# A change to a kernel

A Trainium2 kernel in Tile for eight cores. Each change is traced through the code before it is run; then its result is given, and at the end why.

## The reference

~~~python
import numpy as np
import jax
import jax.numpy as jnp
def _softmax(x, axis=-1):
    return jax.nn.softmax(x, axis=axis)
def _gelu(x):
    return jax.nn.gelu(x, approximate=True)
def _silu(x):
    return jax.nn.silu(x)
def _sigmoid(x):
    return jax.nn.sigmoid(x)
def _layernorm(x, axis=-1, eps=1e-05):
    m = jnp.mean(x, axis=axis, keepdims=True)
    v = jnp.var(x, axis=axis, keepdims=True)
    return (x - m) / jnp.sqrt(v + eps)
def _scatter_add(tgt, idx, src, axis=0):
    return tgt.at[idx].add(src)
def _segment_sum(src, seg, n):
    return jax.ops.segment_sum(src, seg, n)
kernel_name = 'mk_recurrent_d1_jaxref_r8_281d79'
def setup_float32(seed: int=0):
    np.random.seed(seed)
    _w = jnp.asarray
    def _L0_attn_setup():
        import math
        import jax, jax.numpy as jnp
        import numpy as np
        E = 128
        H = 16
        DH = E // H
        R = 8
        ALPHA = 16
        LORA_S = ALPHA / R
        def build_slopes(h):
            start = 2 ** (-2 ** (-(math.log2(h) - 3)))
            return jnp.asarray([start * start ** i for i in range(h)], dtype=jnp.float32)
        def _lora(x, W, A, Bm):
            return x @ W.T + x @ Bm.T @ A.T * LORA_S
        key = jax.random.key(0)
        ks = jax.random.split(key, 12)
        B, T = (2, 256)
        x = jax.random.normal(ks[0], (B, T, E), dtype=jnp.float32)
        def lin(k):
            return jax.random.normal(k, (E, E), dtype=jnp.float32) / math.sqrt(E)
        inp = {'x': x, 'Wq': lin(ks[1]), 'Aq': jax.random.normal(ks[2], (E, R)) * 0.01, 'Bq': jax.random.normal(ks[3], (R, E)) * 0.01, 'Wk': lin(ks[4]), 'Ak': jax.random.normal(ks[5], (E, R)) * 0.01, 'Bk': jax.random.normal(ks[6], (R, E)) * 0.01, 'Wv': lin(ks[7]), 'Av': jax.random.normal(ks[8], (E, R)) * 0.01, 'Bv': jax.random.normal(ks[9], (R, E)) * 0.01, 'Wp': lin(ks[10])}
        return inp
    _L0_attn_in = _L0_attn_setup()
    def _L0_ffn_setup():
        import jax, jax.numpy as jnp
        import numpy as np
        E, D, H = (8, 128, 512)
        B, S = (4, 512)
        TEMPERATURE = 1.0
        key = jax.random.key(0)
        ks = jax.random.split(key, 7)
        sc = 0.02
        return {'x': jax.random.normal(ks[0], (B, S, D), dtype=jnp.float32), 'W1': jax.random.normal(ks[1], (E, D, H), dtype=jnp.float32) * sc, 'b1': jax.random.normal(ks[2], (E, H), dtype=jnp.float32) * sc, 'W2': jax.random.normal(ks[3], (E, H, D), dtype=jnp.float32) * sc, 'b2': jax.random.normal(ks[4], (E, D), dtype=jnp.float32) * sc, 'Wr': jax.random.normal(ks[5], (D, E), dtype=jnp.float32) * sc, 'br': jax.random.normal(ks[6], (E,), dtype=jnp.float32) * sc}
    _L0_ffn_in = _L0_ffn_setup()
    _d = {'L0_attn_x': _L0_attn_in['x'], 'L0_attn_Wq': _L0_attn_in['Wq'], 'L0_attn_Aq': _L0_attn_in['Aq'], 'L0_attn_Bq': _L0_attn_in['Bq'], 'L0_attn_Wk': _L0_attn_in['Wk'], 'L0_attn_Ak': _L0_attn_in['Ak'], 'L0_attn_Bk': _L0_attn_in['Bk'], 'L0_attn_Wv': _L0_attn_in['Wv'], 'L0_attn_Av': _L0_attn_in['Av'], 'L0_attn_Bv': _L0_attn_in['Bv'], 'L0_attn_Wp': _L0_attn_in['Wp'], 'L0_ffn_W1': _L0_ffn_in['W1'], 'L0_ffn_b1': _L0_ffn_in['b1'], 'L0_ffn_W2': _L0_ffn_in['W2'], 'L0_ffn_b2': _L0_ffn_in['b2'], 'L0_ffn_Wr': _L0_ffn_in['Wr'], 'L0_ffn_br': _L0_ffn_in['br']}
    _x0 = _d['L0_attn_x']
    _d['L0_attn_x'] = jax.random.normal(jax.random.fold_in(jax.random.key(0), 1), (16, 256, 128), dtype=_x0.dtype)
    del _x0
    return _d
def reference_float32(L0_attn_x, L0_attn_Wq, L0_attn_Aq, L0_attn_Bq, L0_attn_Wk, L0_attn_Ak, L0_attn_Bk, L0_attn_Wv, L0_attn_Av, L0_attn_Bv, L0_attn_Wp, L0_ffn_W1, L0_ffn_b1, L0_ffn_W2, L0_ffn_b2, L0_ffn_Wr, L0_ffn_br):
    def _L0_attn_ref(x, Wq, Aq, Bq, Wk, Ak, Bk, Wv, Av, Bv, Wp):
        import math
        import jax, jax.numpy as jnp
        import numpy as np
        E = 128
        H = 16
        DH = E // H
        R = 8
        ALPHA = 16
        LORA_S = ALPHA / R
        def build_slopes(h):
            start = 2 ** (-2 ** (-(math.log2(h) - 3)))
            return jnp.asarray([start * start ** i for i in range(h)], dtype=jnp.float32)
        def _lora(x, W, A, Bm):
            return x @ W.T + x @ Bm.T @ A.T * LORA_S
        B, T, _ = x.shape
        slopes = build_slopes(H)
        q = _lora(x, Wq, Aq, Bq).reshape(B, T, H, DH).transpose(0, 2, 1, 3)
        k = _lora(x, Wk, Ak, Bk).reshape(B, T, H, DH).transpose(0, 2, 1, 3)
        v = _lora(x, Wv, Av, Bv).reshape(B, T, H, DH).transpose(0, 2, 1, 3)
        s = jnp.einsum('bhqd,bhkd->bhqk', q, k) / math.sqrt(DH)
        i = jnp.arange(T, dtype=jnp.float32)[:, None]
        j = jnp.arange(T, dtype=jnp.float32)[None, :]
        alibi = slopes[:, None, None] * (i - j)
        mask = jnp.triu(jnp.full((T, T), -jnp.inf, dtype=jnp.float32), 1)
        s = s + alibi[None] + mask
        p = jax.nn.softmax(s, axis=-1)
        o = jnp.einsum('bhqk,bhkd->bhqd', p, v).transpose(0, 2, 1, 3).reshape(B, T, E)
        return o @ Wp.T
    def _L0_ffn_ref(x, W1, b1, W2, b2, Wr, br):
        import jax, jax.numpy as jnp
        import numpy as np
        E, D, H = (8, 128, 512)
        B, S = (4, 512)
        TEMPERATURE = 1.0
        routing_logits = (x @ Wr + br) / TEMPERATURE
        routing_probs = jax.nn.softmax(routing_logits, axis=-1)
        indices = jnp.argmax(routing_probs, axis=-1)
        out = jnp.zeros_like(x)
        num_experts = W1.shape[0]
        for i in range(num_experts):
            mask = (indices == i).astype(x.dtype)[..., None]
            xi = x * mask
            h = jax.nn.relu(xi @ W1[i] + b1[i])
            out = out + (h @ W2[i] + b2[i])
        return out
    x = L0_attn_x
    xn = _layernorm(x, axis=-1)
    s = _L0_attn_ref(xn, L0_attn_Wq, L0_attn_Aq, L0_attn_Bq, L0_attn_Wk, L0_attn_Ak, L0_attn_Bk, L0_attn_Wv, L0_attn_Av, L0_attn_Bv, L0_attn_Wp)
    g = _silu(_L0_ffn_ref(xn, L0_ffn_W1, L0_ffn_b1, L0_ffn_W2, L0_ffn_b2, L0_ffn_Wr, L0_ffn_br))
    x = x + s * g
    return x
_drawn_inputs = setup_float32
def setup_float32(seed=0):
    import zlib
    import numpy as np
    out = dict(_drawn_inputs(seed))
    spreads = {}
    factors = {'L0_attn_Wq': 4.934,
     'L0_attn_Aq': 8.0,
     'L0_attn_Bq': 8.0,
     'L0_attn_Wk': 4.923,
     'L0_attn_Ak': 8.0,
     'L0_attn_Bk': 8.0,
     'L0_attn_Wv': 3.215,
     'L0_attn_Av': 8.0,
     'L0_attn_Bv': 8.0,
     'L0_attn_Wp': 3.233,
     'L0_ffn_W1': 5.006,
     'L0_ffn_b1': 8.0,
     'L0_ffn_W2': 4.081,
     'L0_ffn_b2': 5.131,
     'L0_ffn_Wr': 4.564,
     'L0_ffn_br': 8.0}
    for name, (base, spread) in spreads.items():
        noise = np.random.default_rng([zlib.crc32(name.encode()), seed]).standard_normal(out[name].shape)
        drawn = base * np.exp(spread * noise) if base else spread * noise
        out[name] = jnp.asarray(drawn.astype(out[name].dtype))
    for name, factor in factors.items():
        out[name] = (out[name] * factor).astype(out[name].dtype)
    return out
def setup_inputs():
    return {k: jnp.asarray(v).astype(jnp.bfloat16) for k, v in setup_float32(0).items()}
def reference(**inputs):
    out = reference_float32(**{k: v.astype(jnp.float32) for k, v in inputs.items()})
    return jax.tree.map(lambda v: v.astype(jnp.bfloat16), out)
~~~

## The kernel

This version passes the check below. Lines that stand in the diff are not repeated here, as marked.

~~~python
import numpy as np
import ml_dtypes
import concourse.bass as bass
import concourse.tile as tile
# ... lines 5 to 25 stand in the diff
    psel = np.zeros((128, 512))
    for g in range(4):
        for r in range(4):
            for d in range(8):
# ... lines 30 to 59 stand in the diff
        tc.psum_pool(name="pa", bufs=2) as pa,
        tc.psum_pool(name="pf", bufs=2) as pf,
        tc.psum_pool(name="py", bufs=1) as py,
        tc.psum_pool(name="pm", bufs=1) as pm,
# ... lines 64 to 178 stand in the diff
        nc.tensor.matmul(prl[:, 4], ones[:], wr[:], start=True, stop=True)
# ... lines 180 to 199 stand in the diff
        for c in range(4):
            nc.tensor.matmul(
                pidx[:, c // 2, c % 2], _bc(idx[:, c : c + 1], 1, 128), ident, start=True, stop=True
            )
        idxb = s.tile([128, 2, 256], BF, name="idxb")
# ... lines 205 to 352 stand in the diff
                            inc += bin(get_dma_mask_from_physical(ph, phys0)).count("1")
                        cc.wait_entry_barrier(synchronizes=[every[:]])
                        cc.wait_inc(cc.sems[b], inc, acquire=[every[:]])
                    else:
# ... lines 357 to 363 stand in the diff
                            routing_id=pa0.rid,
                            dma_engine_mask=get_dma_mask_from_physical(me, phys0),
                        )
        nc.sync.dma_start(out=orow[:, 0:2], in_=res[:].rearrange("p b c d -> p b (c d)"))
        ev = every[:].rearrange("p r b f -> p (r b) f")
        nc.sync.dma_start(out=orow[:, 2:9], in_=ev[:, 0:7])
        nc.scalar.dma_start(out=orow[:, 9:16], in_=ev[:, 7:14])
~~~

## The check

Each version is built for the chip and then run in the instruction-level simulator with its race detector on. The run must end, and the outputs must be finite and agree with the reference within bounds. A version can fail by a data race, a semaphore race, a deadlock, NaN or inf, wrong values, a read of memory that it has not written, or a refusal by the build. The simulator fills memory that was never written with NaN and refuses most reads of bytes that still belong to an earlier tile. Tile gives a tile its slot at its first write; tiles of one tag take their slots in the order in which the code first writes them, while other ready work may be reordered; a deadlock over slots is found when the kernel is built.

## Change 1, to the kernel above

~~~diff
--- before.py
+++ after.py
@@ -5,21 +5,20 @@
 from concourse import mybir
 from concourse.libnrt import PhysicalAddress, get_dma_mask_from_physical, logical_to_physical_core_id
 BF = mybir.dt.bfloat16
+F16 = mybir.dt.float16
 F32 = mybir.dt.float32
-FR = mybir.dt.float32r
 ACTF = mybir.ActivationFunctionType
 OP = mybir.AluOpType
 AX = mybir.AxisListType
 NEG = -1.0e30
+MROW = 11
+MSC = 64.0
 def input_shard_spec():
     return {"L0_attn_x": (("core_a", "core_b", "hbm"), None, None)}
 def _bc(ap, axis, n):
     shape = list(ap.shape)
     shape[axis] = n
     return ap.broadcast_to(shape)
-def _round_bits(v, bits):
-    m, e = np.frexp(v)
-    return np.ldexp(np.round(m * 2.0**bits) / 2.0**bits, e)
 def _consts():
     ident = np.eye(128)
     mask = np.where(np.arange(128)[None, :] > np.arange(128)[:, None], NEG, 0.0)
@@ -30,30 +29,29 @@
                 psel[(4 * g + r) * 8 + d, g * 128 + 32 * r + d] = 1.0
     jt = np.zeros((128, 256))
     for p in range(128):
-        if p % 32 in (8, 9):
+        if p % 32 in (8, 9, 10):
             jt[p] = np.arange(256)
-    sel = np.zeros((128, 8))
-    for p in range(128):
-        if p % 32 < 8:
-            sel[p, p % 32] = 1.0
-    cb = np.concatenate([ident, mask, psel, jt, sel, mask.T], axis=1).astype(ml_dtypes.bfloat16)
+        if p % 32 == MROW:
+            jt[p] = MSC
     start = 2.0 ** (-(2.0 ** (-(4 - 3))))
     slopes = [np.float32(start * start**i) for i in range(16)]
     al = np.zeros((128, 4), np.float32)
     for g in range(4):
         for r in range(4):
-            s = float(slopes[4 * g + r])
-            hi = _round_bits(s, 11)
-            al[32 * r + 8, g] = -hi
-            al[32 * r + 9, g] = -(s - hi)
-    return cb, al
+            s = np.float32(slopes[4 * g + r])
+            for k in range(3):
+                part = np.float32(s.astype(ml_dtypes.bfloat16))
+                al[32 * r + 8 + k, g] = -part
+                s = np.float32(s - part)
+    rank = np.tile(8.0 - np.arange(8), (128, 1))
+    return np.concatenate([ident, mask, mask, mask.T, mask.T, psel, jt, al, rank], axis=1).astype(ml_dtypes.bfloat16)
 def kernel(tc, ins, outs):
     nc = tc.nc
     x_d = ins["L0_attn_x"]
     out = outs[0]
-    cb_np, al_np = _consts()
+    cb_np = _consts()
     cb_d = nc.inline_tensor(cb_np, name="cb")
-    al_d = nc.inline_tensor(al_np, name="al")
+    NCB = cb_np.shape[1]
     with (
         tc.sbuf_pool(name="s", bufs=1) as s,
         tc.sbuf_pool(name="w", bufs=2) as w,
@@ -64,115 +62,124 @@
     ):
         x = s.tile([128, 2, 2, 128], BF, name="x")
         nc.sync.dma_start(out=x[:], in_=x_d[:, :, :].rearrange("b (p c) d -> p b c d", c=2))
-        cb = s.tile([128, 1160], BF, name="cb")
+        cb = s.tile([128, NCB], BF, name="cb")
         nc.scalar.dma_start(out=cb[:], in_=cb_d[:, :])
-        wq = {}
-        eng = {"q": nc.sync, "k": nc.scalar, "v": nc.sync, "p": nc.scalar}
-        for n in "qkvp":
-            wq[n] = s.tile([128, 128], BF, name="w" + n)
-            eng[n].dma_start(out=wq[n][:], in_=ins["L0_attn_W" + n][:, :])
-        la, lb = {}, {}
-        for n in "qkv":
-            la[n] = s.tile([128, 8], BF, name="la" + n)
-            nc.gpsimd.dma_start(out=la[n][:], in_=ins["L0_attn_A" + n][:, :])
-            lb[n] = s.tile([8, 128], BF, name="lb" + n)
-            nc.gpsimd.dma_start(out=lb[n][:], in_=ins["L0_attn_B" + n][:, :])
-        al = s.tile([128, 4], F32, name="al")
-        nc.gpsimd.dma_start(out=al[:], in_=al_d[:, :])
+        la = s.tile([128, 3, 32], BF, name="la")
+        nc.vector.memset(la[:], 0.0)
+        wqkv = s.tile([128, 3, 128], BF, name="wqkv")
+        wp = s.tile([128, 128], BF, name="wp")
+        lb = s.tile([128, 128], BF, name="lb")
+        aeng = [nc.sync, nc.scalar, nc.gpsimd]
+        beng = [nc.sync, nc.scalar, nc.gpsimd]
+        for i, n in enumerate("qkv"):
+            aeng[i].dma_start(out=la[:, i, 0:8], in_=ins["L0_attn_A" + n][:, :])
+            beng[i].dma_start(out=lb[32 * i : 32 * i + 8, :], in_=ins["L0_attn_B" + n][:, :])
+            (nc.sync, nc.scalar, nc.sync)[i].dma_start(out=wqkv[:, i], in_=ins["L0_attn_W" + n][:, :])
         wr = s.tile([128, 8], BF, name="wr")
         nc.gpsimd.dma_start(out=wr[:], in_=ins["L0_ffn_Wr"][:, :])
         br = s.tile([128, 8], BF, name="br")
         nc.gpsimd.dma_start(out=br[:], in_=_bc(ins["L0_ffn_br"][:].unsqueeze(0), 0, 128))
         b1 = s.tile([8, 512], BF, name="b1")
-        nc.gpsimd.dma_start(out=b1[:], in_=ins["L0_ffn_b1"][:, :])
+        nc.sync.dma_start(out=b1[:], in_=ins["L0_ffn_b1"][:, :])
         b2 = s.tile([8, 128], BF, name="b2")
-        nc.gpsimd.dma_start(out=b2[:], in_=ins["L0_ffn_b2"][:, :])
+        nc.scalar.dma_start(out=b2[:], in_=ins["L0_ffn_b2"][:, :])
         w1 = s.tile([128, 8, 512], BF, name="w1")
         w2 = s.tile([128, 8, 4, 128], BF, name="w2")
         for h in range(2):
             es = slice(4 * h, 4 * h + 4)
             nc.sync.dma_start(out=w1[:, es], in_=ins["L0_ffn_W1"][es].rearrange("e d h -> d e h"))
             nc.sync.dma_start(out=w2[:, es], in_=ins["L0_ffn_W2"][es].rearrange("e (p c) d -> p e c d", c=4))
+        nc.sync.dma_start(out=wp[:], in_=ins["L0_attn_Wp"][:, :])
         ident = cb[:, 0:128]
-        maskb = cb[:, 128:256]
-        psel = cb[:, 256:768]
-        jt = cb[:, 768:1024]
-        sel = cb[:, 1024:1032]
-        maskbT = cb[:, 1032:1160]
-        every = s.tile([128, 7, 2, 256], BF, name="every")
-        nc.gpsimd.memset(every[:], 0.0)
-        ones = s.tile([128, 128], BF, name="ones")
-        nc.gpsimd.memset(ones[:], 1.0)
-        identr = s.tile([128, 128], FR, name="identr")
-        nc.vector.tensor_copy(identr[:], ident)
+        mask2 = cb[:, 128:384].rearrange("p (n c) -> p n c", c=128)
+        maskT2 = cb[:, 384:640].rearrange("p (n c) -> p n c", c=128)
+        psel = cb[:, 640:1152]
+        jt = cb[:, 1152:1408]
+        alb = cb[:, 1408:1412]
+        rank = cb[:, 1412:1420]
+        tiny = s.tile([128, 4], F32, name="tiny")
+        mhalf = s.tile([128, 4], F32, name="mhalf")
+        wz = s.tile([128, 512], BF, name="wz")
+        nc.vector.memset(tiny[:], 1.0)
+        nc.vector.memset(wz[:], 0.0)
+        nc.gpsimd.memset(mhalf[:], -0.5)
+        tiny2 = s.tile([128, 4], F32, name="tiny2")
+        nc.gpsimd.tensor_tensor(tiny2[:], tiny[:], mhalf[:], OP.pow)
+        tiny3 = s.tile([128, 4], F32, name="tiny3")
+        nc.scalar.activation(tiny3[:], tiny[:], ACTF.Exp)
+        pz = py.tile([128, 512], F32, name="pz", tag="y")
+        for _ in range(8):
+            nc.tensor.matmul(pz[:], wz[:, 0:128], wz[:], start=True, stop=True)
+        al = s.tile([128, 4], F32, name="al")
+        nc.vector.tensor_copy(al[:], alb)
         st = s.tile([128, 4, 6], F32, name="st")
         mv = s.tile([128, 4, 2], F32, name="mv")
         rstd = s.tile([128, 4], F32, name="rstd")
-        xn = s.tile([128, 4, 128], FR, name="xn")
+        xn = s.tile([128, 4, 128], F16, name="xn")
         xc = x[:].rearrange("p b c d -> p (b c) d")
         for c in range(4):
             nc.vector.bn_stats(st[:, c], xc[:, c])
         for c in range(4):
             nc.vector.bn_aggr(mv[:, c], st[:, c])
         ve = s.tile([128, 4], F32, name="ve")
-        mhalf = s.tile([128, 4], F32, name="mhalf")
-        nc.gpsimd.memset(mhalf[:], -0.5)
         nc.vector.tensor_scalar(ve[:], mv[:, :, 1], 1e-5, None, OP.add)
         nc.gpsimd.tensor_tensor(rstd[:], ve[:], mhalf[:], OP.pow)
         for c in range(4):
             nc.vector.tensor_scalar(xn[:, c], xc[:, c], mv[:, c, 0:1], rstd[:, c : c + 1], OP.subtract, OP.mult)
         xT = s.tile([128, 4, 128], BF, name="xT")
-        pt = pm.tile([128, 4, 128], BF, name="pt", tag="m")
+        pt = pf.tile([128, 4, 128], BF, name="pt", tag="f")
         for c in range(4):
             nc.tensor.transpose(pt[:, c], xc[:, c], ident)
         nc.scalar.copy(xT[:], pt[:])
-        xnT = s.tile([128, 2, 256], FR, name="xnT")
-        xnTb = s.tile([128, 2, 256], BF, name="xnTb")
-        pt = pm.tile([128, 2, 2, 128], F32, name="pt", tag="m")
-        for c in range(4):
-            nc.tensor.matmul(pt[:, c // 2, c % 2], xn[:, c], identr[:], start=True, stop=True)
-        for b in range(2):
-            nc.scalar.copy(xnT[:, b].rearrange("d (p c) -> d p c", c=2), pt[:, b].rearrange("d c p -> d p c"))
-        nc.vector.tensor_copy(xnTb[:], xnT[:])
-        wT = {}
-        for n in "qkv":
-            cols = 128 if n == "v" else 512
-            rhs = ident if n == "v" else psel
-            ps = pf.tile([8, 512], F32, name="pla", tag="f")
-            nc.tensor.matmul(ps[:, :cols], la[n][:], rhs, start=True, stop=True)
-            lat = w.tile([8, 512], BF, name="lat")
-            nc.vector.tensor_scalar(lat[:, :cols], ps[:, :cols], 2.0, None, OP.mult)
-            ps = pf.tile([128, 512], F32, name="pw", tag="f")
-            nc.tensor.matmul(ps[:, :cols], wq[n][:], rhs, start=True, stop=False)
-            nc.tensor.matmul(ps[:, :cols], lb[n][:], lat[:, :cols], start=False, stop=True)
-            wT[n] = s.tile([128, cols], FR, name="wT" + n)
-            nc.scalar.activation(wT[n][:], ps[:, :cols], ACTF.Copy, scale=(1.0 / np.sqrt(8.0) if n == "q" else 1.0))
-        wpT = s.tile([128, 128], BF, name="wpT")
-        ps = pf.tile([128, 128], BF, name="pwp", tag="f")
-        nc.tensor.transpose(ps[:], wq["p"][:], ident)
-        nc.vector.tensor_scalar(wpT[:], ps[:], 0.5, None, OP.mult)
+        aT = s.tile([96, 128], BF, name="aT")
+        ps = pf.tile([96, 128], BF, name="paT", tag="f")
+        nc.tensor.transpose(ps[:], la[:].rearrange("p n r -> p (n r)"), ident)
+        nc.scalar.activation(aT[:], ps[:], ACTF.Copy, scale=2.0)
+        pab = pa.tile([128, 2, 512], F32, name="pab", tag="a")
+        pav = pm.tile([128, 128], F32, name="pav", tag="m")
+        for i in range(3):
+            dst = pab[:, i, 0:128] if i < 2 else pav[:]
+            nc.tensor.matmul(dst, aT[32 * i : 32 * i + 8, :], lb[32 * i : 32 * i + 8, :], start=True, stop=True)
+        we = s.tile([128, 3, 128], F16, name="we")
+        nc.vector.tensor_tensor(we[:, 0:2], pab[:, :, 0:128], wqkv[:, 0:2], OP.add)
+        nc.vector.tensor_tensor(we[:, 2], pav[:], wqkv[:, 2], OP.add)
+        xnT = s.tile([128, 2, 256], F16, name="xnT")
+        ptn = pm.tile([128, 2, 2, 128], F32, name="ptn", tag="m")
+        for c in range(4):
+            nc.tensor.matmul(ptn[:, c // 2, c % 2], xn[:, c], ident, start=True, stop=True)
+        pw = pa.tile([128, 2, 512], F32, name="pw", tag="a")
+        nc.tensor.matmul(pw[:, 0], we[:, 0], psel, start=True, stop=True)
+        nc.tensor.matmul(pw[:, 1], we[:, 1], psel, start=True, stop=True)
+        pwv = pf.tile([128, 128], F32, name="pwv", tag="f")
+        nc.tensor.matmul(pwv[:], we[:, 2], ident, start=True, stop=True)
+        wqT = s.tile([128, 512], F16, name="wqT")
+        wkT = s.tile([128, 512], F16, name="wkT")
+        wvT = s.tile([128, 128], F16, name="wvT")
+        nc.scalar.activation(wqT[:], pw[:, 0], ACTF.Copy, scale=1.0 / np.sqrt(8.0))
+        nc.scalar.copy(wkT[:], pw[:, 1])
+        nc.scalar.copy(wvT[:], pwv[:])
+        nc.scalar.copy(xnT[:, 0].rearrange("d (p c) -> d p c", c=2), ptn[:, 0].rearrange("d c p -> d p c"))
+        nc.vector.tensor_copy(xnT[:, 1].rearrange("d (p c) -> d p c", c=2), ptn[:, 1].rearrange("d c p -> d p c"))
         xnT2 = xnT[:].rearrange("d b t -> d (b t)")
         qT, kT = [], []
         for g in range(4):
-            ps = pf.tile([128, 512], F32, name="pq", tag="f")
-            nc.tensor.matmul(ps[:], wT["q"][:, g * 128 : g * 128 + 128], xnT2, start=True, stop=True)
-            qg = s.tile([128, 2, 256], FR, name=f"qT{g}")
-            nc.scalar.activation(qg[:].rearrange("p b t -> p (b t)"), ps[:], ACTF.Identity, bias=al[:, g : g + 1])
+            ps = pa.tile([128, 2, 512], F32, name="pqk", tag="a")
+            nc.tensor.matmul(ps[:, 0], wqT[:, g * 128 : g * 128 + 128], xnT2, start=True, stop=True)
+            nc.tensor.matmul(ps[:, 1], wkT[:, g * 128 : g * 128 + 128], xnT2, start=True, stop=True)
+            qg = s.tile([128, 2, 256], F16, name=f"qT{g}")
+            nc.scalar.activation(qg[:].rearrange("p b t -> p (b t)"), ps[:, 0], ACTF.Identity, bias=al[:, g : g + 1])
+            kg = s.tile([128, 2, 256], F16, name=f"kT{g}")
+            nc.vector.tensor_tensor(
+                kg[:], ps[:, 1].rearrange("p (b t) -> p b t", b=2), _bc(jt.unsqueeze(1), 1, 2), OP.add
+            )
             qT.append(qg)
-            ps = pf.tile([128, 512], F32, name="pk", tag="f")
-            nc.tensor.matmul(ps[:], wT["k"][:, g * 128 : g * 128 + 128], xnT2, start=True, stop=True)
-            kg = s.tile([128, 2, 256], FR, name=f"kT{g}")
-            nc.vector.tensor_tensor(
-                kg[:], ps[:].rearrange("p (b t) -> p b t", b=2), _bc(jt.unsqueeze(1), 1, 2), OP.add
-            )
             kT.append(kg)
-        v1 = s.tile([128, 4, 16, 9], BF, name="v1")
-        nc.gpsimd.memset(v1[:], 1.0)
-        ps = pm.tile([128, 4, 128], F32, name="pv", tag="m")
-        for c in range(4):
-            nc.tensor.matmul(ps[:, c], xnT2[:, c * 128 : c * 128 + 128], wT["v"][:], start=True, stop=True)
-        for c in range(4):
-            nc.scalar.copy(v1[:, c, :, 0:8], ps[:, c].rearrange("p (h d) -> p h d", d=8))
+        ones = s.tile([128, 128], BF, name="ones")
+        nc.gpsimd.memset(ones[:], 1.0)
+        nm = [s.tile([128, 2, 4, 32], BF, name=f"nm{b}") for b in range(2)]
+        mT = [s.tile([128, 2, 128], F16, name=f"mT{i}") for i in range(4)]
+        for b in range(2):
+            nc.gpsimd.memset(nm[b][:], 0.0)
         prl = pm.tile([128, 5, 8], F32, name="prl", tag="m")
         for c in range(4):
             nc.tensor.matmul(prl[:, c], xT[:, c], wr[:], start=True, stop=True)
@@ -180,20 +187,15 @@
         lg = s.tile([128, 5, 8], F32, name="lg")
         nc.vector.tensor_copy(lg[:], prl[:])
         lgc = s.tile([128, 4, 8], F32, name="lgc")
-        for c in range(4):
-            nc.vector.scalar_tensor_tensor(lgc[:, c], lg[:, 4], mv[:, c, 0:1], lg[:, c], OP.mult, OP.subtract)
-        nrs = s.tile([128, 4], F32, name="nrs")
-        nc.vector.tensor_scalar(nrs[:], rstd[:], -1.0, None, OP.mult)
-        for c in range(4):
-            nc.vector.scalar_tensor_tensor(lgc[:, c], lgc[:, c], nrs[:, c : c + 1], br[:], OP.mult, OP.add)
+        nc.vector.tensor_tensor(lgc[:], _bc(mv[:, :, 0:1], 2, 8), _bc(lg[:, 4:5], 1, 4), OP.mult)
+        nc.vector.tensor_tensor(lgc[:], lg[:, 0:4], lgc[:], OP.subtract)
+        nc.vector.tensor_tensor(lgc[:], lgc[:], _bc(rstd[:].unsqueeze(2), 2, 8), OP.mult)
+        nc.vector.tensor_tensor(lgc[:], lgc[:], _bc(br[:].unsqueeze(1), 1, 4), OP.add)
         lmx = s.tile([128, 4], F32, name="lmx")
         nc.vector.tensor_reduce(lmx[:], lgc[:], axis=AX.X, op=OP.max)
         eqm = s.tile([128, 4, 8], F32, name="eqm")
         nc.vector.tensor_tensor(eqm[:], lgc[:], _bc(lmx[:].unsqueeze(2), 2, 8), OP.is_equal)
-        rank = s.tile([128, 8], F32, name="rank")
-        for e in range(8):
-            nc.gpsimd.memset(rank[:, e : e + 1], float(8 - e))
-        nc.vector.tensor_tensor(eqm[:], eqm[:], _bc(rank[:].unsqueeze(1), 1, 4), OP.mult)
+        nc.vector.tensor_tensor(eqm[:], eqm[:], _bc(rank.unsqueeze(1), 1, 4), OP.mult)
         idx = s.tile([128, 4], BF, name="idx")
         nc.vector.tensor_reduce(idx[:], eqm[:], axis=AX.X, op=OP.max)
         pidx = pm.tile([128, 2, 2, 128], F32, name="pidx", tag="m")
@@ -205,148 +207,193 @@
         for b in range(2):
             nc.scalar.copy(idxb[:, b].rearrange("d (p c) -> d p c", c=2), pidx[:, b].rearrange("d c p -> d p c"))
         b1T = s.tile([128, 4, 8], F32, name="b1T")
-        ps = pm.tile([128, 4, 8], F32, name="pb1", tag="m")
-        b1v = b1[:].rearrange("e (p c) -> e p c", c=4)
-        for c in range(4):
-            nc.tensor.matmul(ps[:, c], b1v[:, :, c], ident[0:8, 0:8], start=True, stop=True)
-        nc.vector.tensor_copy(b1T[:], ps[:])
         xm = s.tile([128, 8, 512], BF, name="xm")
-        xnTb2 = xnTb[:].rearrange("d b t -> d (b t)")
         idxb2 = idxb[:].rearrange("d b t -> d (b t)")
-        for e in range(8):
+        def ffn_bias():
+            ps = pf.tile([128, 4, 8], F32, name="pb1", tag="f")
+            b1v = b1[:].rearrange("e (p c) -> e p c", c=4)
+            for c in range(4):
+                nc.tensor.matmul(ps[:, c], b1v[:, :, c], ident[0:8, 0:8], start=True, stop=True)
+            nc.scalar.copy(b1T[:], ps[:])
+        def ffn_mask(e):
             mk = w.tile([128, 512], BF, name="mk")
             nc.vector.tensor_scalar(mk[:], idxb2, float(8 - e), None, OP.is_equal)
-            nc.gpsimd.tensor_tensor(xm[:, e], mk[:], xnTb2, OP.mult)
+            nc.gpsimd.tensor_tensor(xm[:, e], mk[:], xnT2, OP.mult)
+        v1 = s.tile([128, 4, 16, 9], F16, name="v1")
+        nc.gpsimd.memset(v1[:], 1.0)
+        def vproj():
+            ps = pm.tile([128, 4, 128], F32, name="pv", tag="m")
+            for c in range(4):
+                nc.tensor.matmul(ps[:, c], xnT2[:, c * 128 : c * 128 + 128], wvT[:], start=True, stop=True)
+            nc.scalar.copy(v1[:, :, :, 0:8], ps[:].rearrange("p c (h d) -> p c h d", d=8))
+        wpT = s.tile([128, 128], BF, name="wpT")
+        def wp_prep():
+            ps = pf.tile([128, 128], BF, name="pwp", tag="f")
+            nc.tensor.transpose(ps[:], wp[:], ident)
+            nc.scalar.activation(wpT[:], ps[:], ACTF.Copy, scale=0.5)
         yT = py.tile([128, 512], F32, name="yT", tag="y")
-        state = {"n": 0}
-        def ffn(e):
+        hq = []
+        def ffn_up(n):
+            e, c = divmod(n, 4)
             w1v = w1[:, e].rearrange("d (p c) -> d p c", c=4)
-            for c in range(4):
-                ps = pf.tile([128, 512], F32, name="ph", tag="f")
-                nc.tensor.matmul(ps[:], w1v[:, :, c], xm[:, e], start=True, stop=True)
-                h = w.tile([128, 512], BF, name="h", bufs=4)
-                if e < 6:
-                    nc.scalar.activation(h[:], ps[:], ACTF.Relu, bias=b1T[:, c, e : e + 1])
-                else:
-                    nc.vector.tensor_scalar(h[:], ps[:], b1T[:, c, e : e + 1], 0.0, OP.add, OP.max)
-                nc.tensor.matmul(yT[:], w2[:, e, c], h[:], start=(e == 0 and c == 0), stop=False)
-            if e == 7:
+            ps = pf.tile([128, 512], F32, name="ph", tag="f")
+            nc.tensor.matmul(ps[:], w1v[:, :, c], xm[:, e], start=True, stop=True)
+            h = w.tile([128, 512], BF, name="h", bufs=4)
+            if n % 5 < 3:
+                nc.scalar.activation(h[:], ps[:], ACTF.Relu, bias=b1T[:, c, e : e + 1])
+            else:
+                nc.vector.tensor_scalar(h[:], ps[:], b1T[:, c, e : e + 1], 0.0, OP.add, OP.max)
+            hq.append((e, c, h))
+        def ffn_down():
+            e, c, h = hq.pop(0)
+            nc.tensor.matmul(yT[:], w2[:, e, c], h[:], start=(e == 0 and c == 0), stop=False)
+            if e == 7 and c == 3:
                 ob = _bc(ones[0:8, 0:1], 1, 512)
                 nc.tensor.matmul(yT[:], b2[:], ob, start=False, stop=True)
-        nm = [s.tile([128, 4, 32], BF, name=f"nm{b}") for b in range(2)]
-        mT = [s.tile([128, 128], BF, name=f"mT{b}") for b in range(2)]
-        for b in range(2):
-            nc.gpsimd.memset(nm[b][:], 0.0)
-        def pass1(b, g):
-            m3 = mx[b]
-            for rr in range(2):
-                S = pa.tile([128, 2, 512], F32, name="S", tag="a")
-                for k in range(2):
-                    r = 2 * rr + k
-                    q = qT[g][32 * r : 32 * r + 10, b]
-                    kk = kT[g][32 * r : 32 * r + 10, b]
-                    nc.tensor.matmul(S[:, k, 0:128], q[:, 0:128], kk[:, 0:128], start=True, stop=False, skip_group_check=True)
-                    nc.tensor.matmul(S[:, k, 128:384], q[:, 128:256], kk[:, 0:256], start=False, stop=False, skip_group_check=True)
-                for k in range(2):
-                    nc.tensor.matmul(S[:, k, 0:128], ident, maskb, start=False, stop=False, skip_group_check=True)
-                    nc.tensor.matmul(S[:, k, 256:384], ident, maskb, start=False, stop=True, skip_group_check=True)
-                nc.vector.tensor_reduce(
-                    m3[:, g, 2 * rr : 2 * rr + 2, :],
-                    S[:, :, 0:384].rearrange("p k (n c) -> p k n c", c=128),
-                    axis=AX.X,
-                    op=OP.max,
+        mx = [s.tile([128, 4, 4, 3], F32, name=f"mx{b}") for b in range(2)]
+        def rows(n):
+            b, g, rr = n // 8, (n // 2) % 4, n % 2
+            return b, g, rr
+        def pass1(n):
+            b, g, rr = rows(n)
+            S = pa.tile([128, 2, 512], F32, name="S", tag="a")
+            for k in range(2):
+                r = 2 * rr + k
+                q = qT[g][32 * r : 32 * r + MROW, b]
+                kk = kT[g][32 * r : 32 * r + MROW, b]
+                nc.tensor.matmul(S[:, k, 0:128], q[:, 0:128], kk[:, 0:128], start=True, stop=False, skip_group_check=True)
+                nc.tensor.matmul(S[:, k, 128:384], q[:, 128:256], kk[:, 0:256], start=False, stop=False, skip_group_check=True)
+            for k in range(2):
+                dg = S[:, k].rearrange("p (n c) -> p n c", c=128)[:, 0:4:2][:, 0:2]
+                nc.tensor.matmul(dg, ident, mask2, start=False, stop=True, skip_group_check=True)
+            nc.vector.tensor_reduce(
+                mx[b][:, g, 2 * rr : 2 * rr + 2, :],
+                S[:, :, 0:384].rearrange("p k (n c) -> p k n c", c=128),
+                axis=AX.X,
+                op=OP.max,
+            )
+        def fold(b, hf):
+            i = 2 * b + hf
+            gs = slice(2 * hf, 2 * hf + 2)
+            nmv = nm[b][:, :, :, gs].rearrange("p q r g -> p q g r")
+            nc.vector.tensor_copy(nmv[:, 0], mx[b][:, gs, :, 0])
+            nc.vector.tensor_tensor(nmv[:, 1], mx[b][:, gs, :, 1], mx[b][:, gs, :, 2], OP.max)
+            ps = pf.tile([128, 2, 128], BF, name="pmT", tag="f")
+            for q in range(2):
+                nc.tensor.transpose(ps[:, q], nm[b][:, q].rearrange("p r i -> p (r i)"), ident)
+            nc.scalar.activation(mT[i][:], ps[:], ACTF.Copy, scale=-1.0 / MSC)
+            for g in range(2 * hf, 2 * hf + 2):
+                nc.sync.dma_start(
+                    out=qT[g][MROW : MROW + 97 : 32, b], in_=mT[i][g : g + 97 : 32].rearrange("p q t -> p (q t)")
                 )
-        mx = [s.tile([128, 4, 4, 3], F32, name=f"mx{b}") for b in range(2)]
-        def fold(b):
-            nmv = nm[b][:, :, 0:8].rearrange("p r (g q) -> p g r q", q=2)
-            nc.vector.tensor_scalar(nmv[:, :, :, 0], mx[b][:, :, :, 0], -1.0, None, OP.mult)
-            m1 = w.tile([128, 4, 4], F32, name="m1")
-            nc.vector.tensor_tensor(m1[:], mx[b][:, :, :, 1], mx[b][:, :, :, 2], OP.max)
-            nc.vector.tensor_scalar(nmv[:, :, :, 1], m1[:], -1.0, None, OP.mult)
-            ps = pm.tile([128, 128], BF, name="pmT", tag="m")
-            nc.tensor.transpose(ps[:], nm[b][:].rearrange("p r i -> p (r i)"), ident)
-            nc.vector.tensor_copy(mT[b][:], ps[:])
         o = s.tile([128, 2, 2, 128], BF, name="o")
         oT = s.tile([128, 2, 256], BF, name="oT")
-        def pass2(b):
-            po = pm.tile([128, 2, 16, 9], F32, name="po", tag="m")
-            for g in range(4):
-                for rr in range(2):
-                    S = pa.tile([128, 2, 512], F32, name="S", tag="a")
-                    for k in range(2):
-                        r = 2 * rr + k
-                        q = qT[g][32 * r : 32 * r + 10, b]
-                        kk = kT[g][32 * r : 32 * r + 10, b]
-                        nc.tensor.matmul(S[:, k, 0:256], kk[:, 0:128], q[:, 0:256], start=True, stop=False, skip_group_check=True)
-                        nc.tensor.matmul(S[:, k, 256:384], kk[:, 128:256], q[:, 128:256], start=False, stop=False, skip_group_check=True)
-                        for blk, qb in ((0, 0), (1, 1), (2, 1)):
-                            sl = _bc(sel[32 * r : 32 * r + 8, 2 * g + qb : 2 * g + qb + 1], 1, 128)
-                            nc.tensor.matmul(
-                                S[:, k, blk * 128 : blk * 128 + 128],
-                                sl,
-                                mT[b][32 * r : 32 * r + 8, :],
-                                start=False,
-                                stop=False,
-                                skip_group_check=True,
-                            )
-                    for k in range(2):
-                        nc.tensor.matmul(S[:, k, 0:128], ident, maskbT, start=False, stop=False, skip_group_check=True)
-                        nc.tensor.matmul(S[:, k, 256:384], ident, maskbT, start=False, stop=True, skip_group_check=True)
-                    P = w.tile([128, 2, 384], BF, name="P", bufs=3)
-                    nc.scalar.activation(P[:], S[:, :, 0:384], ACTF.Exp)
-                    for k in range(2):
-                        hh = 4 * g + 2 * rr + k
-                        nc.tensor.matmul(po[:, 0, hh], P[:, k, 0:128], v1[:, 2 * b, hh], start=True, stop=True, skip_group_check=True)
-                        nc.tensor.matmul(po[:, 1, hh], P[:, k, 128:256], v1[:, 2 * b, hh], start=True, stop=False, skip_group_check=True)
-                        nc.tensor.matmul(po[:, 1, hh], P[:, k, 256:384], v1[:, 2 * b + 1, hh], start=False, stop=True, skip_group_check=True)
+        pend = {}
+        po = {}
+        def pass2(n):
+            b, g, rr = rows(n)
+            S = pa.tile([128, 2, 512], F32, name="S", tag="a")
+            for k in range(2):
+                r = 2 * rr + k
+                q = qT[g][32 * r : 32 * r + MROW + 1, b]
+                kk = kT[g][32 * r : 32 * r + MROW + 1, b]
+                nc.tensor.matmul(S[:, k, 0:256], kk[:, 0:128], q[:, 0:256], start=True, stop=False, skip_group_check=True)
+                nc.tensor.matmul(S[:, k, 256:384], kk[:, 128:256], q[:, 128:256], start=False, stop=False, skip_group_check=True)
+            for k in range(2):
+                dg = S[:, k].rearrange("p (n c) -> p n c", c=128)[:, 0:4:2][:, 0:2]
+                nc.tensor.matmul(dg, ident, maskT2, start=False, stop=True, skip_group_check=True)
+            P = w.tile([128, 2, 384], F16, name="P", bufs=3)
+            nc.scalar.activation(P[:], S[:, :, 0:384], ACTF.Exp)
+            pend[n] = P
+        def pv(n):
+            b, g, rr = rows(n)
+            P = pend.pop(n)
+            if n % 8 == 0:
+                po[b] = pm.tile([128, 2, 16, 9], F32, name="po", tag="m")
+            p = po[b]
+            for k in range(2):
+                hh = 4 * g + 2 * rr + k
+                nc.tensor.matmul(p[:, 0, hh], P[:, k, 0:128], v1[:, 2 * b, hh], start=True, stop=True, skip_group_check=True)
+                nc.tensor.matmul(p[:, 1, hh], P[:, k, 128:256], v1[:, 2 * b, hh], start=True, stop=False, skip_group_check=True)
+                nc.tensor.matmul(p[:, 1, hh], P[:, k, 256:384], v1[:, 2 * b + 1, hh], start=False, stop=True, skip_group_check=True)
+        def norm(b):
+            p = po[b]
             rc = w.tile([128, 2, 16], F32, name="rc")
-            nc.vector.reciprocal(rc[:], po[:, :, :, 8])
+            nc.vector.reciprocal(rc[:], p[:, :, :, 8])
             nc.vector.tensor_tensor(
-                o[:, b].rearrange("p q (h d) -> p q h d", d=8), po[:, :, :, 0:8], _bc(rc[:].unsqueeze(3), 3, 8), OP.mult
+                o[:, b].rearrange("p q (h d) -> p q h d", d=8), p[:, :, :, 0:8], _bc(rc[:].unsqueeze(3), 3, 8), OP.mult
             )
             pt = pf.tile([128, 2, 128], BF, name="poT", tag="f")
             for qb in range(2):
                 nc.tensor.transpose(pt[:, qb], o[:, b, qb], ident)
             nc.vector.tensor_copy(oT[:, b], pt[:].rearrange("d q t -> d (q t)"))
-        for b in range(2):
-            for g in range(4):
-                pass1(b, g)
-            fold(b)
-        for e in range(8):
-            ffn(e)
         th = s.tile([128, 512], F32, name="th")
         gT = s.tile([128, 2, 256], BF, name="gT")
-        nc.scalar.activation(th[:], yT[:], ACTF.Tanh, scale=0.5)
-        nc.vector.scalar_tensor_tensor(gT[:].rearrange("d b t -> d (b t)"), th[:], 1.0, yT[:], OP.add, OP.mult)
         gt = s.tile([128, 2, 2, 128], BF, name="gt")
-        pt = pf.tile([128, 2, 2, 128], BF, name="pgt", tag="f")
-        for b in range(2):
-            gv = gT[:, b].rearrange("d (p c) -> d p c", c=2)
-            for c in range(2):
-                nc.tensor.transpose(pt[:, b, c], gv[:, :, c], ident)
-        nc.vector.tensor_copy(gt[:], pt[:])
+        def gate():
+            nc.scalar.activation(th[:], yT[:], ACTF.Tanh, scale=0.5)
+            nc.vector.scalar_tensor_tensor(gT[:].rearrange("d b t -> d (b t)"), th[:], 1.0, yT[:], OP.add, OP.mult)
+            pt = pf.tile([128, 2, 2, 128], BF, name="pgt", tag="f")
+            for b in range(2):
+                gv = gT[:, b].rearrange("d (p c) -> d p c", c=2)
+                for c in range(2):
+                    nc.tensor.transpose(pt[:, b, c], gv[:, :, c], ident)
+            nc.vector.tensor_copy(gt[:], pt[:])
         res = s.tile([128, 2, 2, 128], BF, name="res")
         orow = out[:, :, :].rearrange("b (p c) d -> p b (c d)", c=2)
         def final(b):
-            ps = pm.tile([128, 2, 128], F32, name="pao", tag="m")
+            ps = pf.tile([128, 2, 128], F32, name="pao", tag="f")
             ov = oT[:, b].rearrange("d (p c) -> d p c", c=2)
             for c in range(2):
                 nc.tensor.matmul(ps[:, c], ov[:, :, c], wpT[:], start=True, stop=True)
             t = w.tile([128, 2, 128], F32, name="t")
             nc.vector.tensor_tensor(t[:], ps[:], gt[:, b], OP.mult)
             nc.vector.tensor_tensor(res[:, b], t[:], x[:, b], OP.add)
+        every = s.tile([128, 7, 2, 256], BF, name="every")
+        SK = 6
+        nf = 0
+        ffn_bias()
+        for e in range(8):
+            ffn_mask(e)
+        for i in range(16 + SK + 1):
+            if i < 16:
+                pass1(i)
+            if SK <= i < 16 + SK:
+                pass2(i - SK)
+            if i == 0:
+                vproj()
+            for _ in range(2):
+                if nf < 32 and i >= 1:
+                    ffn_up(nf)
+                    nf += 1
+                    if len(hq) > 2:
+                        ffn_down()
+            if nf == 32:
+                while hq:
+                    ffn_down()
+            if i - SK - 1 >= 0:
+                pv(i - SK - 1)
+            if i < 16 and i % 4 == 3:
+                fold(i // 8, (i // 4) % 2)
+            if i == 2:
+                wp_prep()
+            if i == 3:
+                nc.gpsimd.memset(every[:], 0.0)
+            if i == SK + 8:
+                norm(0)
+            if i == 18:
+                gate()
+                final(0)
+        norm(1)
+        final(1)
         groups = [list(range(8))]
-        pass2(0)
-        final(0)
-        pass2(1)
-        final(1)
         with tc.collective(replica_groups=groups, shared_outs=[every[:]], sems=2) as cc:
             for b in range(2):
                 for arm in tc.SwitchCoreId([mybir.EngineType.Pool], n=256):
                     base = arm.logical - arm.logical % 8
-                    rank = arm.logical % 8
+                    rank_ = arm.logical % 8
                     phys0 = logical_to_physical_core_id(base, arm.node_id_4) % 128
-                    if rank == 0:
+                    if rank_ == 0:
                         inc = 0
                         for r in range(1, 8):
                             ph = logical_to_physical_core_id(base + r, arm.node_id_4) % 128
@@ -357,7 +404,7 @@
                         me = int(arm) % 128
                         pa0 = PhysicalAddress.from_phys(phys0)
                         cc.remote_dma(
-                            every[:, rank - 1, b],
+                            every[:, rank_ - 1, b],
                             res[:, b].rearrange("p c d -> p (c d)"),
                             remote_sem=cc.sems[b],
                             pid=pa0.pnc,
~~~

### Trace

1. Hunks in order.
 - Header and `_consts`: `F16` replaces `FR`; alibi becomes three bf16 parts; `MROW = 11`, `MSC = 64.0`; `cb` is now 1420 wide.
 - Loads: `la` [128,3,32], `lb` rows 32i..32i+7, `wqkv`; warm-up tiles, and `pz` on tag `y`.
 - Weights: `paT`, `pab`, `pav`, `ptn`, `pw`, `pwv`, `pqk` on tags f, a, m; `we` in pool `s`.
 - Router: `lgc` with broadcasts; `rank` from `cb`.
 - FFN and attention become functions interleaved in a 23-trip loop; `fold` puts the row maximum into `qT` row 11 by DMA.
 - `every` is declared late and cleared at trip 3; the rank local becomes `rank_`.

2. Constants. Widths are 128+128+128+128+128+512+256+4+8 = 1420. The slices follow: `mask2` 128:384, `maskT2` 384:640, `psel` 640:1152, `jt` 1152:1408, `alb` 1408:1412, `rank` 1412:1420. Residual parts are bf16 already, so the cast of `al` loses nothing. The smallest slope is 2^-8, so its third part is near 2^-25 and may vanish in fp16; times 255 that is under 1e-5. Closed.

3. PSUM banks. `pa` has two slots of [128,2,512] F32, 4 banks; `pf` 2, `py` 1, `pm` 1: 8 in all. `pab`, `pw`, `pqk` and `S` have one shape. `ptn` is 2x2x128 F32, exactly one bank, as are `yT` and `ph`; `po` is 288 floats.

4. LoRA. `la` is zeroed before the partial DMAs, so all 96 transposed columns are defined. `aT[32i+r, e]` is 2A[e,r]. The three matmuls read `lb[32 * i : 32 * i + 8, :]`, exactly the rows loaded; unwritten `lb` rows are not read. Could row tiles 0, 32 and 64 collide in a bank? The Trainium skill's PSUM page forbids different row tiles writing one bank at once. Destinations are `pab` bank 0, `pab` bank 1 and `pav`, three banks. The result 2AB added to W gives x(W+2AB)^T, as the reference. `tensor_tensor` has one PSUM input. Closed.

5. Mixed operands: `nc.tensor.matmul(ptn[...], xn[:, c], ident...)` takes F16 against BF, and `we` against `psel` likewise. Is that legal? Both are two-byte formats, neither fp32; the Trainium skill does not say whether fp16 and bf16 may be paired. No printed rule refuses it; this remains a small open risk. Products with 0/1 are exact in fp32.

6. Same bank by two engines: `nc.scalar.copy(xnT[:, 0]...ptn[:, 0])` and `nc.vector.tensor_copy(xnT[:, 1]...ptn[:, 1])` read one bank. The PSUM page counts read against read as a collision. Tile's bank tracker serializes any same-bank pair of two engines within a tensor, so the two copies are ordered. For `pqk`, ScalarE reads bank 0 and VectorE bank 1.

7. Router. `prl[:, 4]` is the column sum of `wr`; `ones` is set by GpSimd before that matmul. `lgc` = lg − mean·colsum, times `rstd`, plus `br`: the old formula with its sign pair removed. Broadcast shapes are [128,4,1] to 8 and [128,1,8] to 4. `rank` gives 8..1, matching `float(8 - e)`. Closed.

8. Loop trips. i=0: `pass1(0)`, `vproj`. i=3: `pass1(3)`, FFN chunks 4 and 5, `fold(0,0)`, `memset(every)`. i=6: `pass1(6)`, `pass2(0)`. i=7: `pass2(1)`, `pv(0)`, `fold(0,1)`. i=14: `pass2(8)`, `pv(7)`, `norm(0)`. i=15: `pv(8)` opens `po[1]`. i=18: `gate`, `final(0)`. i=22: `pv(15)`, then `norm(1)`, `final(1)`.
 Folds: n=0..3 are g 0,0,1,1, so `fold(0,0)` has both its groups. `pass2(4)` (g=2) at i=10 follows `fold(0,1)` at i=7; `pass2(8)` at 14 follows `fold(1,0)` at 11; `pass2(12)` at 18 follows `fold(1,1)` at 15. All reads of row 11 come after its write in code, so Tile orders them.

9. Slot deadlock? Tag m runs `pav`, `ptn`, `prl`, `pidx`, `pv`, `po[0]`, `po[1]`. `po[0]` last read is `norm(0)` at i=14, `po[1]` first written at i=15. `norm` and `final` take PSUM from tag f, whose tiles each end within their function. `P` has 3 slots: `pass2(n+1)` precedes `pv(n)`, two live. `h` has 4 slots: `len(hq) > 2` holds at most three. FFN: two per trip from i=1 gives 32 at i=16, where `while hq` drains, before `gate`. `yT` waits only for the eight `pz` matmuls. No cycle.

10. The maximum row. `nm` is [128,2,4,32]; the transpose of `nm[b][:, q]` puts (r,g) on row 32r+g. Source `mT[i][g : g + 97 : 32]` is rows g, g+32, g+64, g+96; destination rows `MROW : MROW + 97 : 32` are 11, 43, 75, 107. Both sides are [4,256], both F16, so no cast on the sync queue. Does a 32-row step break the partition rule? The step is in dim 0, and the DMA page says the DGE takes the partition from dim 0; the one-row rule is stated for compute engines. `kT` row 11 holds 0 + 64, so the product is 64·(−max/64). Rows 8 to 10 hold j on the key side. Pass 1 reads rows 0..10 (`+ MROW`), pass 2 rows 0..11. Row 11 of `qT` is zero before the DMA.
 A bf16 maximum near 300 is off by at most 1, and shifts a whole row alike, so exp stays near e in fp16 `P`; no overflow. The ones column of `v1` divides it out.

11. Masks. `dg` takes columns 0:128 and 256:384 of one bank. In pass 1 these are (q0,k0) and (q1,k1); in pass 2 the same blocks transposed with `maskT2`. Only the first matmul per bank has `start=True`; later columns find cleared bits and overwrite, then the mask adds. The PSUM page states that rule. The row tiles of k=0 and k=1 go to different banks, and the 128-row mask matmul overlaps each row group.

12. Precision. fp16 carries 11 bits for q and k; the removed `_round_bits(s, 11)` suggests fp32r kept about as many. Values near 5 to 30 fit fp16. Score error is a few hundredths, softened by the softmax average and the bf16 output. Open but unlikely to exceed bounds.

13. Collective. `every` is fully cleared at i=3 and remains in `shared_outs`; `cc.wait_entry_barrier(synchronizes=[every[:]])` stands unchanged in the code between the clear and `cc.wait_inc`. `rank_` replaces every use in the arms, so the `rank` slice of `cb` is not confused with it. `res[:, b]` is written by `final(b)` before the collective.

14. Weighing: no certain fault. The riskiest new access is the strided DMA into `qT` row 11, closed by `MROW : MROW + 97 : 32` and `fold` preceding the `pass2` that reads it. Residual risks are the fp16/bf16 pairing and fp16 scores. The forecast is a pass.

Verdict before the run: it passes the check (chance of passing: 82 in 100).

### Result

The version passed the check.

## Why change 1 passed

A near version gave wrong values:

~~~text
AssertionError: relative error 6.934958e-01 > 2e-2
assert 0.6934957720121904 < 0.02
~~~

From that version to this one:

~~~diff
--- before.py
+++ after.py
@@ -263,5 +263,5 @@
                 kk = kT[g][32 * r : 32 * r + MROW, b]
                 nc.tensor.matmul(S[:, k, 0:128], q[:, 0:128], kk[:, 0:128], start=True, stop=False, skip_group_check=True)
-                nc.tensor.matmul(S[:, k, 128:384], q[:, 128:256], kk[:, 0:256], start=True, stop=False, skip_group_check=True)
+                nc.tensor.matmul(S[:, k, 128:384], q[:, 128:256], kk[:, 0:256], start=False, stop=False, skip_group_check=True)
             for k in range(2):
                 dg = S[:, k].rearrange("p (n c) -> p n c", c=128)[:, 0:4:2][:, 0:2]
@@ -299,5 +299,5 @@
                 kk = kT[g][32 * r : 32 * r + MROW + 1, b]
                 nc.tensor.matmul(S[:, k, 0:256], kk[:, 0:128], q[:, 0:256], start=True, stop=False, skip_group_check=True)
-                nc.tensor.matmul(S[:, k, 256:384], kk[:, 128:256], q[:, 128:256], start=True, stop=False, skip_group_check=True)
+                nc.tensor.matmul(S[:, k, 256:384], kk[:, 128:256], q[:, 128:256], start=False, stop=False, skip_group_check=True)
             for k in range(2):
                 dg = S[:, k].rearrange("p (n c) -> p n c", c=128)[:, 0:4:2][:, 0:2]
~~~

Each `S` bank receives two score matmuls and then one mask matmul that adds onto blocks of both. In `pass1` the mask goes through `dg` onto columns 0:128 and 256:384 with `start=False`. For the mask to add, the bits of columns 0:128 must still be set when it runs.

The line that keeps this right is the second score matmul, `S[:, k, 128:384], ... start=False`. By the Trainium skill's PSUM page, a first matmul clears the written bits of its whole 2 KiB bank, not only its own columns; a matmul without the flag overwrites where the bit is clear. So columns 128:384 are overwritten and columns 0:128 keep their bits.

The near version sets `start=True` there, and likewise on `S[:, k, 256:384]` in `pass2`. That clears the bits of the earlier columns. The mask matmul then replaces block 0:128 by the bare mask instead of adding. In `pass2` the first query block loses its scores and its row maximum, so its softmax turns uniform over the unmasked keys. The result is finite, which fits the message `relative error 6.934958e-01 > 2e-2`. The message names no buffer, but these two flags are the only lines that differ.

On a chip. No chip run of this version is shown, and a pass in the simulator leaves that open.

The trace in hindsight. The forecast was right, and step 11 decided it: it names the single `start=True` per bank and the overwrite of cleared columns, the very point where the near version breaks.

Step 2 is false in "its third part is near 2^-25", said of the slope 2^-8. The start is 2^-0.5, so the slopes are 2^-0.5 to 2^-8. The slope 2^-8 is exact in bf16 and its later parts are zero; a nonzero third part belongs to the odd powers of 2^-0.5.

The other counts hold: 1420 columns, 8 PSUM banks, 32 FFN chunks by i=16, and `pass2(12)` at 18 after its fold at 15. The pass settles, for this check, the doubts of steps 5 and 12 on mixed fp16 and bf16 operands and on fp16 scores. Step 12's reading of the old precision was a guess.

To carry over. When one matmul adds onto several column blocks of a PSUM bank, check that only the first matmul issued in that bank × quadrant has `start=True`, because a later one there clears the written bits of the other columns too.
